# A change to a kernel

A Trainium2 kernel in raw Bass. Each change is traced through the code before it is run; then its result is given, and at the end why.

## The inputs

The reference program's inputs, by name, type and shape:

~~~text
x: float32 [384, 1024]
src: int32 [6528]
dst: int32 [6528]
edge_type_5: int32 [6528]
L0_gnn_edge_type_weights: float32 [4]
L0_gnn_wq: float32 [1024, 1024]
L0_gnn_bq: float32 [1024]
L0_gnn_wk: float32 [1024, 1024]
L0_gnn_bk: float32 [1024]
L0_gnn_wv: float32 [1024, 1024]
L0_gnn_bv: float32 [1024]
L0_gnn_wiq: float32 [1024, 1024]
L0_gnn_biq: float32 [1024]
L0_gnn_wik: float32 [1024, 1024]
L0_gnn_bik: float32 [1024]
L0_gnn_wiv: float32 [1024, 1024]
L0_gnn_biv: float32 [1024]
L0_gnn_wo: float32 [1024, 1024]
L0_gnn_bo: float32 [1024]
L0_ffn_clip_x: float32 [1]
L0_ffn_clip_down: float32 [1]
L0_ffn_w_gate: float32 [352, 1024]
L0_ffn_w_up: float32 [352, 1024]
L0_ffn_w_down: float32 [1024, 352]
~~~

## The kernel

This version passes the check below. Parts that the changes do not touch are left out, as marked.

~~~python
from contextlib import ExitStack
import concourse.bass as bass
from concourse import mybir
F32 = mybir.dt.float32
F32R = mybir.dt.float32r
BF16 = mybir.dt.bfloat16
F16 = mybir.dt.float16
I32 = mybir.dt.int32
ALU = mybir.AluOpType
ACT = mybir.ActivationFunctionType
X_AXIS = mybir.AxisListType.X
AXES = (X_AXIS, mybir.AxisListType.XY)
P = 128
N = 384
NT = N // P
C = 1024
KT = C // P
D = 64
HC = C // 2
E = 6528
EPS = 7
EC = 8 * EPS
ONE_HOT = (7, 6)
I_F = 352
I_TILES = [(0, P), (P, P), (2 * P, I_F - 2 * P)]
# ... lines 26 to 31 stand in the diff
MAGIC = 1.5 * 2.0 ** 23
NO_EDGE = -1e30
QMAX = 127.0
LN_EPS = 1e-5
SCALE = 1.0 / D ** 0.5
BIAS_V, BIAS_Q, BIAS_K, BIAS_IQ, BIAS_IK, BIAS_IV = (KT * i for i in range(6))
CODE_LOW = -108
def gnn_ffn(nc, x, weights, biases, bias_o, edge_cols, edge_rows, edge_w, clips,
            w_gate_up, w_down, key_rows, down_scale_row, out):
    with ExitStack() as ctx:
        def sb(name, shape, dt):
            return ctx.enter_context(nc.sbuf_tensor(name, shape, dt))
        def sem(name):
            return ctx.enter_context(nc.semaphore(name))
        X = sb("X", [P, NT, C], F32)
        XT = [sb(f"XT{i}", [P, KT, N], F32R) for i in range(2)]
        AT = [sb(f"AT{i}", [P, KT, N], F32R) for i in range(2)]
        QT = [sb(f"QT{i}", [P, KT, N], F32R) for i in range(2)]
        V2 = sb("V2", [P, NT, C], F32)
        stage = sb("stage", [P, STAGE, C], F32)
# ... lines 52 to 58 stand in the diff
        guT = sb("guT", [P, KT, 2 * I_F], BF16)
        wdT = sb("wdT", [P, IT, C], BF16)
        ident = sb("ident", [P, P], F32)
        wide = sb("wide", [P, 5 * P], BF16)
        tri = sb("tri", [P, P], BF16)
        iota = sb("iota", [P, N], F16)
        ones = sb("ones", [1, P], F32)
        bias = sb("bias", [P, 6 * KT], F32)
        edges = sb("edges", [P, 3, EC], I32)
# ... lines 68 to 74 left out
        clip = sb("clip", [P, 4, 2], F32)
        stats = sb("stats", [P, NT, 2, 6], F32)
        mv = sb("mv", [P, NT, 2], F32)
        rs = sb("rs", [P, 6, NT], F32)
        smx = sb("smx", [P, 4, 2 * NT], F32)
        wsc = sb("wsc", [P, 3, 2 * IT], F32)
        kinds = sb("kinds", [P, 4], F32)
        dsc = sb("dsc", [P, 4, KT], F32)
        ds_row = key_row[0:KT, :]
# ... lines 84 to 90 stand in the diff
        same = scratch[:, 2 * EPS * P:2 * EPS * P + EPS * P // 2].bitcast(BF16).rearrange("p (e j) -> p e j", e=EPS)
        onehot = scratch[:, 0:EPS * N].bitcast(BF16).rearrange("p (e s n) -> p e s n", e=EPS, s=2)
        gu_in = [V2[:, 0:2, HC:C], scratch[:, 0:C].rearrange("p (b c) -> p b c", b=2), V2[:, 0:2, 0:HC]]
        dn_in = [V2[:, 2, HC:HC + I_F], scratch[:, C:C + I_F], V2[:, 2, 0:I_F]]
        at = 2 * EPS * P + EPS * P // 2
        gu_q = scratch[:, at:at + C // 2].bitcast(BF16).rearrange("p (b c) -> p b c", b=2)
        dn_q = scratch[:, at + C // 2:at + C // 2 + I_F // 2].bitcast(BF16)
        SM = [scratch[:, h * NT * N:(h + 1) * NT * N].rearrange("p (t n) -> p t n", t=NT) for h in range(2)]
        mask = scratch[:, 2 * NT * N:3 * NT * N].rearrange("p (t n) -> p t n", t=NT)
        bo_bc = guT[:, :, :].rearrange("p k i -> p (k i)")[:, 0:2 * C].bitcast(F32)
        at = KT * N // 2
        xqT = scratch[:, 0:at].bitcast(BF16).rearrange("p (k n) -> p k n", k=KT)
        hq = scratch[:, at:at + IT * N // 2].bitcast(BF16).rearrange("p (i n) -> p i n", i=IT)
        at += IT * N // 2
        xq = [area.bitcast(BF16).rearrange("p (t c) -> p t c", t=NT)
              for area in (stage[:, 1, 0:NT * HC // 2], scratch[:, at:at + NT * HC // 2])]
        ds_bc = stage[:, 0, :]
        sig, hid = V2[:, :, 0:N], V2[:, :, HC:HC + N]
# ... lines 109 to 115 stand in the diff
            area, at_c = (QT, (c - RING) * C) if c < 7 else (AT, 0)
            return [area[i][:, :, :].rearrange("p k n -> p (k n)")[:, at_c:at_c + C] for i in range(2)]
        def xq_ps(b):
            return PS[:, 4 + b, :].bitcast(BF16)[:, 0:2 * N].rearrange("p (k n) -> p k n", k=2)
        stage_in = [sem(f"stage_in{i}") for i in range(STAGE)]
        w_high = sem("w_high")
        w_low = sem("w_low")
        w_used = sem("w_used")
# ... lines 124 to 134 left out
        t_full = sem("t_full")
        t_high = sem("t_high")
        t_low = sem("t_low")
        proj_high = sem("proj_high")
        proj_low = sem("proj_low")
# ... lines 140 to 145 left out
        oh_used = sem("oh_used")
        diag_ready = sem("diag_ready")
        code_full = sem("code_full")
        ffn_in = [sem(f"ffn_in{i}") for i in range(2)]
# ... lines 150 to 159 stand in the diff
        vp_seen = sem("vp_seen")
        vp_low = sem("vp_low")
        o_full = sem("o_full")
        o_high = sem("o_high")
        o_low = sem("o_low")
# ... lines 165 to 172 left out
        wo_full = sem("wo_full")
# ... lines 174 to 198 left out
            def step(self, ins):
                self.link(ins)
                self.join()
        block = ctx.enter_context(nc.Block())
        @block.sync
        def _(sp):
            def load(c, slot):
                sp.dma_start(stage[:, slot, :], weights[bass.ds(c, 1), :, :].rearrange("c p n -> p (c n)")
                             ).then_inc(stage_in[slot], 16)
            def load_ffn(i, j):
                slot = j % 2
                sp.wait_ge(ffn_q, 4 * i + (j + 1))
                buf = 2 if i == 0 and slot == 1 else slot
                if j < IT:
                    sp.dma_start(gu_in[buf], w_gate_up[bass.ds(IT * i + j, 1), :, :].rearrange(
                        "s p (b n) -> p (s b) n", b=2)
                                 ).then_inc(ffn_in[slot], 16)
                sp.dma_start(dn_in[buf], w_down[bass.ds(4 * i + j, 1), :, :].rearrange("s p n -> p (s n)")
                             ).then_inc(ffn_in[slot], 16)
            for t in (0, 2):
                sp.dma_start(X[:, t, :], x[t * P:(t + 1) * P, :]).then_inc(x_in[t], 16)
            for c in range(STAGE):
                load(c, c)
            def chunks(first, last):
                with sp.Fori(first // 2, last // 2) as i:
                    for j in range(2):
                        sp.wait_ge(w_low, 2 * i + (j - 1))
# ... lines 226 to 230 left out
            def keys_and_chunks(first, last):
                with sp.Fori(first, last) as i:
                    for j in range(2):
# ... lines 234 to 236 left out
                        sp.wait_ge(w_low, 2 * i + (j + 3))
                        load(2 * i + (j + 4), j)
            keys_and_chunks(0, 2)
            sp.wait_ge(t_full, KT)
# ... lines 241 to 244 left out
            for s in range(2, 8):
                sp.wait_ge(w_low, s + 9)
# ... lines 247 to 255 left out
            sp.wait_ge(w_low, CHUNKS - 1)
            sp.dma_start(ds_bc, down_scale_row.rearrange("(a n) -> a n", a=1).to_broadcast([P, C])
                         ).then_inc(dsbc_in, 16)
            for m in range(NT):
                for hf in range(2):
                    cs = slice(hf * HC, (hf + 1) * HC)
                    sp.wait_ge(y_out[hf], m + 1)
                    sp.dma_start(out[m * P:(m + 1) * P, cs], X[:, m, cs]).then_inc(out_done, 16)
            sp.wait_ge(out_done, 16 * 2 * NT)
        @block.gpsimd
        def _(pool):
            pool.memset(ident[:, :], 0.0).then_inc(consts, 1)
# ... lines 268 to 274 left out
            pool.affine_select(out=ident[:, :], in_=ident[:, :], compare_op=ALU.not_equal, fill=1.0,
                               base=0, pattern=[[-1, P]], channel_multiplier=1).then_inc(consts, 1)
            pool.affine_select(out=wide[:, 2 * P:3 * P], in_=wide[:, 2 * P:3 * P], compare_op=ALU.not_equal,
                               fill=1.0, base=0, pattern=[[-1, P]], channel_multiplier=1).then_inc(consts, 1)
            pool.affine_select(out=tri[:, :], in_=tri[:, :], compare_op=ALU.is_ge,
                               fill=0.0, base=-1, pattern=[[1, P]], channel_multiplier=-1).then_inc(consts, 1)
            pool.iota(iota_i, pattern=[[1, N]], base=0, channel_multiplier=0).then_inc(consts, 1)
            pool.iota(code_e[:, :], pattern=[[4, EC]], base=CODE_LOW + 127,
# ... lines 283 to 290 stand in the diff
                    pool.wait_ge(bc_in, 16)
                    pool.wait_ge(y_ready, NT)
                if c >= 2:
                    m, hf = (c - 2) // 2, c % 2
                    cs = slice(hf * HC, (hf + 1) * HC)
                    pool.tensor_tensor(X[:, m, cs], X[:, m, cs], bo_bc[:, cs], ALU.add).then_inc(bo_added, 1)
            with pool.Fori(0, 6) as i:
                for j in range(4):
                    low(4 * i + (CIV + j), j)
            for c in range(CPAIR, CPAIR + 4):
                low(c, c % RING)
            def spare_low(c):
                pool.wait_ge(w_high, c + 1)
# ... lines 304 to 326 stand in the diff
            for c in range(53, CHUNKS):
                spare_low(c)
            for t in range(0, 2 * NT, 2):
                pool.wait_ge(d_scaled, t + 1)
                pool.tensor_tensor(X[:, t // 2, 0:HC], X[:, t // 2, 0:HC], V2[:, t // 2, 0:HC], ALU.add
                                   ).then_inc(y_out[0], 1)
        @block.scalar
        def _(act):
            chain = Chain(act, act_chain)
            act.dma_start(X[:, 1, :], x[P:2 * P, :]).then_inc(x_in[1], 16)
            act.dma_start(edge_row[:, :, :], edge_rows).then_inc(edges_in, 16)
            act.dma_start(edges[:, :, :], edge_cols).then_inc(edges_in, 16)
            act.dma_start(bias[:, :], biases).then_inc(small_in, 16)
# ... lines 340 to 343 left out
            act.dma_start(bo_bc, bias_o.rearrange("(a n) -> a n", a=1).to_broadcast([P, C])).then_inc(bc_in, 16)
            act.wait_ge(consts, 10)
            chain.step(act.activation(rs[:, 4, :], kinds[:, 0:NT], ACT.Sqrt))
            def high(c2, c, slot):
                act.wait_ge(stage_in[slot % STAGE], 16 * (c2 + 1))
                act.wait_ge(w_used, c + 1)
                act.activation(ring[0][:, slot, :], stage[:, slot % STAGE, :], ACT.Copy).then_inc(w_high, 1)
            def spare_high(c):
                act.wait_ge(stage_in[c % STAGE], 16 * (c // 2 + 1))
                act.wait_ge(w_used, RING + (CO if c == CHUNKS - 1 else CO - 1))
                act.activation(wo_chunk(c - CO)[0], stage[:, c % STAGE, :], ACT.Copy).then_inc(w_high, 1)
            def t_take(tau, bank, dst):
                act.wait_ge(t_full, tau + 1)
                act.activation(dst, PS[:, bank, 0:N], ACT.Copy).then_inc(t_high, 1)
# ... lines 358 to 364 left out
            def early(dst, chunk0, bias0):
                with act.Fori(0, 2) as i:
                    for j in range(4):
                        high(2 * i + ((chunk0 + AHEAD + j) // 2), 4 * i + (chunk0 + AHEAD + j), (j + AHEAD) % RING)
                        act.wait_ge(w_used, 4 * i + (RING + chunk0 + j + 1))
                        act.activation(dst[0][:, bass.ds(4 * i + j, 1), :].rearrange("p k n -> p (k n)"),
                                       PS[:, PROJ + j % 2, 0:N], ACT.Identity,
                                       bias=bias[:, bass.ds(4 * i + (bias0 + j), 1)]).then_inc(proj_high, 1)
# ... lines 373 to 375 left out
            with act.Fori(0, 2) as i:
                for j in range(4):
                    high(2 * i + ((CIV + AHEAD + j) // 2), 4 * i + (CIV + AHEAD + j), (j + AHEAD) % RING)
                    if j == 3:
                        act.wait_ge(w_used, 4 * i + (RING + CIV + 4))
# ... lines 381 to 385 left out
                    if j < IT:
                        i0, iw = I_TILES[j]
                        act.activation(guT[:, :, bass.ds(I_F * i + i0, iw)], gu_ps[:, :, 0:iw], ACT.Copy)
                    for t, (_, iw) in enumerate(I_TILES):
                        ins = act.activation(wdT[0:iw, t, bass.ds(4 * P * i + j * P, P)], dn_ps[0:iw, t, :], ACT.Copy)
                    ins.then_inc(ffn_evac, 1)
            chain.step(act.activation(ew[:, 1, :], ew[:, 0, :], ACT.Abs))
            chain.step(act.activation(ew[:, 2, :], ew[:, 1, :], ACT.Exp, scale=-1.0))
            act.activation(ew[:, 3, :], ew[:, 2, :], ACT.Ln, bias=1.0).then_inc(soft_in, 1)
            act.activation(clip[:, 1, :], clip[:, 0, :], ACT.Exp, scale=-1.0).then_inc(soft_in, 1)
            early(QT, CQ, BIAS_Q)
# ... lines 397 to 464 stand in the diff
                act.wait_ge(var_ready, NT + m + 1)
                act.activation(rs[:, 1, m:m + 1], rs[:, 0, m:m + 1], ACT.Sqrt).then_inc(root_ready, 1)
                act.activation(V2[:, m, :], X[:, m, :], ACT.Identity, bias=nmean[:, m:m + 1]).then_inc(centred, 1)
            chain.step(act.activation(rs[:, 4, :], kinds[:, 0:NT], ACT.Sigmoid))
            act.wait_ge(centred, NT)
            act.wait_ge(x_scaled, 1)
            for hf in range(2):
                for m in range(NT):
                    half = V2[:, m, hf * HC:(hf + 1) * HC]
                    act.activation(half, half, ACT.Copy, scale=rs[:, 5, m:m + 1]).then_inc(t_ready, 1)
# ... lines 475 to 478 left out
            for i, (_, iw) in enumerate(I_TILES):
                act.wait_ge(gu_full, i + 1)
                act.activation(sig[0:iw, i, :], PS[0:iw, GATE[i], 0:N], ACT.Sigmoid,
                               scale=wsc[0:iw, 2, i:i + 1]).then_inc(sig_ready, 1)
            act.wait_ge(h_scale, 1)
            for i, (_, iw) in enumerate(I_TILES):
                act.activation(hid[0:iw, i, :], hid[0:iw, i, :], ACT.Copy,
                               scale=gmx[0:iw, 12:13]).then_inc(ht_ready, 1)
            act.wait_ge(dsbc_in, 16)
            act.activation(ds_bc, ds_bc, ACT.Copy, scale=gmx[:, 10:11]).then_inc(ds_scaled, 1)
        @block.tensor
# ... lines 490 to 496 stand in the diff
                for k in range(KT):
                    ins = pe.transpose(PS[:, k, m * P:(m + 1) * P], V2[:, m, k * P:(k + 1) * P], ident[:, :])
                    if m == NT - 1:
                        ins.then_inc(t_full, 1)
            def passes(outs, lhs, rhs, start, stop):
                for n, (a, b) in enumerate(((0, 0), (0, 1), (1, 0))):
                    ins = pe.matmul(outs, lhs[a], rhs[b], start=start and n == 0, stop=stop and n == 2,
                                    skip_group_check=True)
                return ins
            def begin(c, a):
                pe.wait_ge(w_low, c + 1)
                if a is not None:
                    pe.wait_ge(proj_low, a + 1)
            def part(slot, bank, src, ks, after=None, turned=False):
                w = [ring[i][:, slot, :].rearrange("p (k o) -> p k o", k=KT) for i in range(2)]
                for k in ks:
                    if turned:
                        pe.wait_ge(t_low, k + 3)
                    ins = passes(PS[:, PROJ + bank, 0:N], [w[i][:, k, :] for i in range(2)],
                                 [src[i][:, k, :] for i in range(2)], k == 0, k == KT - 1)
                    if after and k < KT - 1:
                        after(k)
                return ins
            def finish(ins):
                ins.then_inc(w_used, 1)
            def project(c, a, slot, src):
                begin(c, a)
                finish(part(slot, slot % 2, src, range(KT)))
            with pe.Fori(0, 2) as i:
                for j in range(4):
                    begin(4 * i + j, 4 * i + j)
                    pe.wait_ge(t_low, j + 3)
# ... lines 529 to 539 left out
            with pe.Fori(0, 2) as i:
                for j in range(4):
                    pe.wait_ge(w_low, 4 * i + (CIV + j + 1))
                    pe.wait_ge(proj_low, 2 * j + 4)
                    w = [ring[s][:, j, :].rearrange("p (k o) -> p k o", k=2) for s in range(2)]
                    for k2 in range(2):
                        k = 2 * j + k2
                        for m in range(NT):
                            if k == 0:
                                pe.wait_ge(acc_free, NT * i + (m + 1))
                                if m == 2:
                                    pe.wait_ge(proj_low, 7 + 2)
# ... lines 552 to 567 left out
            with pe.Fori(0, 2) as i:
                for j in range(4):
                    first = 2 * sum(ONE_HOT) * i + (sum(ONE_HOT) * (j // 2) + ONE_HOT[0] * (j % 2))
# ... lines 571 to 573 left out
                    finish(part(j, j % 2, XT, range(KT), lambda k: edge(first + k, k) if k < ONE_HOT[j % 2] else None))
            for s in range(NT):
                ins = pe.matmul(PS[:, ACC + s, 0:N], wide[:, 0:P], wide[:, 0:N], start=False, stop=True,
                                skip_group_check=True)
            ins.then_inc(code_full, 1)
            with pe.Fori(0, 2) as i:
                for j in range(4):
# ... lines 581 to 694 stand in the diff
            def reduce_max(n):
                row, all_rows = RED[n]
                for i in range(3):
                    pe.wait_ge(red_t, 3 * n + i + 1)
                    ins = pe.transpose(PS[0:1, row, i * P:(i + 1) * P], gmx[:, 4 * n + i:4 * n + i + 1], ident[:, :])
# ... lines 700 to 706 left out
            def turn_ints(k):
# ... lines 708 to 710 left out
                for k2 in range(2):
                    for m in range(NT):
                        cs = slice((k % 2 * 2 + k2) * P, (k % 2 * 2 + k2 + 1) * P)
# ... lines 714 to 733 left out
            for t in range(2 * NT):
                m, hf = t // 2, t % 2
                for i, (_, iw) in enumerate(I_TILES):
                    if t == 0:
                        pe.wait_ge(hq_ready, i + 1)
                    ins = pe.matmul(PS[:, DOWN[t], :], hq[0:iw, i, m * P:(m + 1) * P],
                                    wdT[0:iw, i, hf * HC:(hf + 1) * HC], start=(i == 0), stop=(i == IT - 1))
                ins.then_inc(d_full, 1)
        @block.vector
        def _(dve):
            chain = Chain(dve, dve_chain)
            dve.sem_inc(t_low, 2)
            dve.sem_inc(proj_low, 2)
            dve.sem_inc(acc_free, NT)
# ... lines 748 to 755 stand in the diff
                chain.join()
                chain.step(dve.bn_aggr(mv[:, m, :], stats[:, m, :, :].rearrange("p a b -> p (a b)")))
                dve.tensor_scalar(rs[:, 0, m:m + 1], mv[:, m, 1:2], LN_EPS, None, ALU.add).then_inc(var_ready, 1)
            def norm(n, m):
# ... lines 760 to 762 left out
                chain.step(dve.scalar_tensor_tensor(two, inv, v, root, ALU.mult, ALU.add))
                chain.step(dve.tensor_scalar(two, two, 0.5, None, ALU.mult))
                chain.step(dve.reciprocal(inv, two))
                dve.tensor_scalar(V2[:, m, :], X[:, m, :], mv[:, m, 0:1], inv,
                                  ALU.subtract, ALU.mult).then_inc(y_ready, 1)
# ... lines 768 to 774 left out
            dve.scalar_tensor_tensor(key_row[:, :], edge_row[:, 0, :], float(N), edge_row[:, 1, :],
                                     ALU.mult, ALU.add).then_inc(keys_made, 1)
            def t_rest(tau, bank, high, low):
                dve.wait_ge(t_high, tau + 1)
                dve.tensor_tensor(low, PS[:, bank, 0:N], high.bitcast(F32), ALU.subtract).then_inc(t_low, 1)
# ... lines 780 to 795 left out
            dve.tensor_scalar(diag[:, :], ident[:, :], 1.75 * 2.0 ** (CODE_LOW - 4), None,
                              ALU.mult).then_inc(diag_ready, 1)
            def tile_low(a, k, b, dst, col):
                dve.wait_ge(proj_high, a + 1)
                at_k = [dst[s][:, bass.ds(k, 1), :].rearrange("p k n -> p (k n)") for s in range(2)]
                dve.scalar_tensor_tensor(at_k[1], PS[:, PROJ + b, 0:N], bias[:, bass.ds(col, 1)],
                                         at_k[0].bitcast(F32), ALU.add, ALU.subtract).then_inc(proj_low, 1)
# ... lines 803 to 835 left out
            base = chain.n
# ... lines 837 to 886 left out
            base = chain.n
            with dve.Fori(0, 4) as w:
                chain.n = 2 * w + base
                tile_low(2 * w + 16, 2 * w, 0, AT, 2 * w + BIAS_K)
                chain.step(dve.tensor_scalar(SM[1], kind, kinds[:, bass.ds(w, 1)], ew[:, 5, bass.ds(w, 1)],
                                             ALU.is_equal, ALU.mult))
                tile_low(2 * w + 17, 2 * w + 1, 1, AT, 2 * w + (BIAS_K + 1))
                chain.step(dve.tensor_tensor(mask, mask, SM[1], ALU.add))
            chain.n = base + 8
            dve.wait_ge(ds_turned, 1)
# ... lines 897 to 972 stand in the diff
                row, all_rows = RED[n]
                dve.wait_ge(red_b, 2 * n + 1)
                dve.tensor_reduce(gmx[0:1, 8:9], PS[0:1, row, 0:3 * P], X_AXIS, ALU.max).then_inc(red_m, 1)
                dve.wait_ge(red_b, 2 * n + 2)
                chain.step(dve.tensor_tensor(gmx[:, 9 + n:10 + n], PS[:, all_rows, 0:1], clip[:, 2, n:n + 1], ALU.mult))
            most, least, over, under = (smx[:, c, :] for c in range(4))
            for m in range(NT):
                mean, inv = mv[:, m, 0:1], rs[:, 2, m:m + 1]
                for hf in range(2):
                    t = 2 * m + hf
# ... lines 983 to 989 stand in the diff
                        chain.link(dve.tensor_reduce(least[:, t:t + 1], X[:, m, cs], X_AXIS, ALU.min))
                chain.join()
                chain.step(dve.bn_aggr(mv[:, m, :], stats[:, m, :, :].rearrange("p a b -> p (a b)")))
                dve.tensor_scalar(nmean[:, m:m + 1], mean, -1.0, None, ALU.mult)
                dve.tensor_scalar(rs[:, 0, m:m + 1], mv[:, m, 1:2], LN_EPS, None, ALU.add).then_inc(var_ready, 1)
                if m == NT - 1:
                    chain.step(dve.tensor_reduce(least[:, t:t + 1], X[:, m, cs], X_AXIS, ALU.min))
# ... lines 997 to 1008 left out
                dve.tensor_tensor(gmx[:, m:m + 1], over[:, m:m + 1], inv, ALU.mult).then_inc(red_t, 1)
            greatest(0)
            chain.step(dve.reciprocal(gmx[:, 11:12], gmx[:, 9:10]))
            dve.tensor_scalar(rs[:, 5, :], rs[:, 2, :], gmx[:, 11:12], None, ALU.mult).then_inc(x_scaled, 1)
            dve.tensor_scalar(wsc[:, 2, :], wsc[:, 1, :], gmx[:, 9:10], 2.0, ALU.mult, ALU.mult).then_inc(scales_ready, 1)
# ... lines 1014 to 1016 left out
            for hf in range(2):
                for m in range(NT):
                    dve.wait_ge(t_ready, NT * hf + m + 1)
                    round_off(V2[:, m, hf * HC:(hf + 1) * HC], xq[hf][:, m, :]).then_inc(xq_ready, 1)
# ... lines 1021 to 1040 left out
            for t in range(2 * NT):
                m, cs = t // 2, slice(t % 2 * HC, (t % 2 + 1) * HC)
                dve.wait_ge(d_full, t + 1)
                dve.tensor_tensor(V2[:, m, cs], PS[:, DOWN[t], :], ds_bc[:, cs], ALU.mult).then_inc(d_scaled, 1)
                if t % 2:
                    dve.wait_ge(d_scaled, t + 1)
                    dve.tensor_tensor(X[:, m, cs], X[:, m, cs], V2[:, m, cs], ALU.add).then_inc(y_out[1], 1)
NAMES = ["x", "weights", "biases", "bias_o", "edge_cols", "edge_rows", "edge_w", "clips",
         "w_gate_up", "w_down"]
def layout(x, src, dst, edge_type_5, L0_gnn_edge_type_weights, L0_gnn_wq, L0_gnn_bq, L0_gnn_wk, L0_gnn_bk,
# ... lines 1051 to 1053 left out
    def tiles(w):
# ... lines 1055 to 1090 left out
~~~

## The check

Each version is built for the chip and then run in the instruction-level simulator with its race detector on. The run must end, and the outputs must be finite and agree with the reference within bounds. A version can fail by a data race, a semaphore race, a deadlock, NaN or inf, wrong values, a read of memory that it has not written, or a refusal by the build. The simulator fills memory that was never written with NaN and refuses most reads of bytes that still belong to an earlier tile. The race detector takes semaphore waits and drains, with what follows from them, as order. Queue order serves between TensorE's matmuls and transposes, except in the row-tile case below; on another engine it does not order a compute instruction's write after an earlier compute instruction's read, whatever the distance. It also counts as data races, when nothing orders them, two engines on one PSUM bank and 32-partition quadrant, reads included; two matmuls from different row tiles of one tiling mode into one bank and quadrant; and two Pool instructions in which different Q7 cores both read or both write the same 16 partitions, the cores being counted from each operand's start partition. A wait on an engine's compute instruction covers its earlier compute instructions. Most reads of SBUF or PSUM bytes last written under another tensor's name are refused, padding included.

## Change 1, to the kernel above

~~~diff
--- before.py
+++ after.py
@@ -26,6 +26,7 @@
 IT = len(I_TILES)
 RING = 4
 STAGE = 2
+PIECES = [slice(q * C // 4, (q + 1) * C // 4) for q in range(4)]
 CV, CIV, CQ, CK, CPAIR, CO = 0, 8, 16, 24, 32, 48
 CHUNKS = 56
 AHEAD = 2
@@ -52,7 +53,7 @@
         ring = [sb(f"ring{i}", [P, RING, C], F32R) for i in range(2)]
         scratch = sb("scratch", [P, 3 * NT * N], F32)
         PT = [[sb(f"PT{h}{i}", [P, NT, N], F32R) for i in range(2)] for h in range(2)]
-        Q2 = [sb(f"Q2{i}", [P, N], F32R) for i in range(2)]
+        Q2 = [[sb(f"Q2{b}{i}", [P, N], F32R) for i in range(2)] for b in range(2)]
         K2 = [sb(f"K2{i}", [P, N], F32R) for i in range(2)]
         ROWS = [slice(h * D, h * D + D) for h in range(2)]
         VA = [sb(f"VA{h}", [P, NT, P], F32R) for h in range(2)]
@@ -84,7 +85,11 @@
         gmx = sb("gmx", [P, 13], F32)
         nmean = sb("nmean", [P, NT], F32)
         PS = ctx.enter_context(nc.psum_tensor("PS", [P, 8, HC], F32))
-        PROJ, TPOSE, SCORE, OUT = 0, 2, 4, 6
+        PROJ, TPOSE, OUT = 0, 2, 1
+        def score_bank(p, h, m):
+            return 2 + h * NT + m if p < 7 else 2 + (2 * m + h) % 4
+        def turn_bank(p, h, m):
+            return 2 + h * NT + m if p < 7 else 2 + (h * NT + m) % 4
         ACC = 4
         INNER_V = (7, 6, 0)
         key_bc = scratch[:, 0:2 * EPS * P].rearrange("p (b e j) -> p b e j", b=2, e=EPS)
@@ -109,7 +114,7 @@
         iota_i = scratch[:, 3 * C:3 * C + N].bitcast(I32)
         gu_ps = PS[:, 2, :].bitcast(BF16).rearrange("p (k i) -> p k i", k=KT)
         dn_ps = PS[:, 3, :].bitcast(BF16)[:, 0:IT * P].rearrange("p (i o) -> p i o", i=IT)
-        WO, GATE, UP, DOWN, RED = (0, 4, 6), (0, 1, 2), (3, 6, 7), (0, 1, 2, 3, 6, 7), ((2, 3), (4, 5))
+        WO, GATE, UP, DOWN, RED = ((0, 6), (7, 4), (5, 2)), (0, 1, 2), (3, 6, 7), (0, 1, 2, 3, 6, 7), ((1, 3), (4, 5))
         def wo_chunk(c):
             if c < RING:
                 return [ring[i][:, c, :] for i in range(2)]
@@ -150,10 +155,10 @@
         ffn_q = sem("ffn_q")
         ffn_full = sem("ffn_full")
         ffn_evac = sem("ffn_evac")
-        s_full = sem("s_full")
+        s_full = [sem(f"s_full{h}") for h in range(2)]
         s_seen = sem("s_seen")
         s_free = sem("s_free")
-        nb_ready = sem("nb_ready")
+        greatest_in = sem("greatest_in")
         exp_done = sem("exp_done")
         p_ready = sem("p_ready")
         vp_high = sem("vp_high")
@@ -283,8 +288,10 @@
                       channel_multiplier=0).then_inc(consts, 1)
             def low(c, slot):
                 pool.wait_ge(w_high, c + 1)
-                pool.tensor_tensor(ring[1][:, slot, :], stage[:, slot % STAGE, :],
-                                   ring[0][:, slot, :].bitcast(F32), ALU.subtract).then_inc(w_low, 1)
+                for piece in PIECES:
+                    ins = pool.tensor_tensor(ring[1][:, slot, piece], stage[:, slot % STAGE, piece],
+                                             ring[0][:, slot, piece].bitcast(F32), ALU.subtract)
+                ins.then_inc(w_low, 1)
             for c in range(CIV):
                 low(c, c % RING)
                 if c == 2:
@@ -304,23 +311,24 @@
                 high, low_part = wo_chunk(c - CO)
                 pool.tensor_tensor(low_part, stage[:, c % STAGE, :], high.bitcast(F32), ALU.subtract).then_inc(w_low, 1)
             def pair_v(u):
-                pool.wait_ge(o_full, 2 * u + 1)
                 for h, r in enumerate(ROWS):
-                    pool.tensor_copy(VA[h][:, :, r], V2[:, :, bass.ds(u * P + h * D, D)]).then_inc(vp_high, 1)
-                for h, r in enumerate(ROWS):
-                    pool.wait_ge(vp_high, 2 * u + (h + 1))
+                    if u:
+                        pool.wait_ge(o_full, 2 * u + h - 1)
+                    pool.tensor_copy(VA[h][:, :, r], V2[:, :, u * P + h * D:u * P + h * D + D]).then_inc(vp_high, 1)
+                    pool.wait_ge(vp_high, 2 * u + h + 1)
                     pool.sem_inc(vp_seen, 1)
-                    pool.tensor_tensor(VA[h][:, :, ROWS[1 - h]], V2[:, :, bass.ds(u * P + h * D, D)],
+                    pool.tensor_tensor(VA[h][:, :, ROWS[1 - h]], V2[:, :, u * P + h * D:u * P + h * D + D],
                                        VA[h][:, :, r].bitcast(F32), ALU.subtract).then_inc(vp_low, 1)
             pair_v(0)
-            low(36, 0)
-            low(37, 1)
-            with pool.Fori(0, 3) as i:
-                for b in range(2):
-                    low(4 * i + (38 + 2 * b), (2 + 2 * b) % RING)
-                    low(4 * i + (39 + 2 * b), (3 + 2 * b) % RING)
-                    pair_v(2 * i + (b + 1))
+            for c in range(CPAIR + 4, 48):
+                low(c, c % RING)
+                if c % 2 == 0 and c >= 40:
+                    pair_v((c - 38) // 2)
+            low(48, 0)
+            pair_v(5)
+            low(49, 1)
             low(50, 2)
+            pair_v(6)
             low(51, 3)
             spare_low(52)
             pair_v(7)
@@ -397,68 +405,69 @@
             early(AT, CK, BIAS_K)
             def q_high(t):
                 act.wait_ge(w_used, 2 * t + (RING + CPAIR + 1))
-                act.activation(Q2[0][:, :], PS[:, PROJ, 0:N], ACT.Identity,
-                               bias=bias[:, bass.ds(t + BIAS_IQ, 1)]).then_inc(proj_high, 1)
+                act.activation(Q2[t % 2][0][:, :], PS[:, PROJ, 0:N], ACT.Identity,
+                               bias=bias[:, BIAS_IQ + t:BIAS_IQ + t + 1]).then_inc(proj_high, 1)
             def k_high(t):
                 act.wait_ge(w_used, 2 * t + (RING + CPAIR + 2))
-                act.activation(K2[0][:, :], PS[:, PROJ + 1, 0:N], ACT.Identity,
-                               bias=bias[:, bass.ds(t + BIAS_IK, 1)]).then_inc(proj_high, 1)
+                act.activation(K2[0][:, :], PS[:, PROJ + (t < 2), 0:N], ACT.Identity,
+                               bias=bias[:, BIAS_IK + t:BIAS_IK + t + 1]).then_inc(proj_high, 1)
             def exps(p, h):
-                act.wait_ge(nb_ready, 2 * p + (h + 1))
+                act.wait_ge(greatest_in, 2 * p + h + 1)
                 for m in range(NT):
-                    ins = act.activation(SM[h][:, m, :], SM[h][:, m, :], ACT.Exp, scale=SCALE,
-                                         bias=smx[:, 1, h * NT + m:h * NT + m + 1],
+                    ins = act.activation(SM[h][:, m, :], SM[h][:, m, :], ACT.Exp, scale=-1.0,
+                                         bias=smx[:, 0, h * NT + m:h * NT + m + 1],
                                          accum_out=smx[:, 2, h * NT + m:h * NT + m + 1])
                 ins.then_inc(exp_done, 1)
             def o_take(u, h):
                 r = slice(h * D, h * D + D)
-                act.wait_ge(o_full, 2 * u + (h + 2))
-                act.activation(XT[0][r, bass.ds(u, 1), :].rearrange("p k n -> p (k n)"), PS[r, OUT + h, 0:N],
-                               ACT.Identity, bias=bias[r, bass.ds(u + BIAS_IV, 1)]).then_inc(o_high, 1)
-            def probs_high(u, first, last):
-                for n in range(first, last):
-                    t_take(6 * u + (8 + n), TPOSE + n % 2, PT[n // NT][0][:, n % NT, :])
-            high(17, 34, 2)
+                act.wait_ge(o_full, 2 * u + h + 1)
+                act.activation(XT[0][r, u, :], PS[r, OUT, 0:N], ACT.Identity,
+                               bias=bias[r, BIAS_IV + u:BIAS_IV + u + 1]).then_inc(o_high, 1)
+            def probs_high(u, h):
+                for m in range(NT):
+                    t_take(6 * u + (KT + h * NT + m), turn_bank(u, h, m), PT[h][0][:, m, :])
+            def pair_high(c):
+                high(c // 2, c, c % RING)
+            pair_high(34)
             q_high(0)
-            high(17, 35, 3)
+            pair_high(35)
             k_high(0)
-            high(18, 36, 0)
-            exps(0, 0)
+            pair_high(36)
             q_high(1)
-            exps(0, 1)
-            probs_high(0, 0, 2)
-            high(18, 37, 1)
-            def pair(u, half, c, slot):
-                probs_high(u, 2, 4)
-                k_high(u + 1)
-                probs_high(u, 4, 6)
-                high(half, c, slot)
-                o_take(u, 0)
-                high(half, c + 1, slot + 1)
+            for u in range(-1, 5):
+                if u >= 0:
+                    o_take(u, 0)
                 exps(u + 1, 0)
-                q_high(u + 2)
                 exps(u + 1, 1)
-                probs_high(u + 1, 0, 2)
-                o_take(u, 1)
-            with act.Fori(0, 3) as i:
-                for b in range(2):
-                    pair(2 * i + b, 2 * i + (19 + b), 4 * i + (38 + 2 * b), (2 + 2 * b) % RING)
-            high(25, 50, 2)
-            probs_high(6, 2, 4)
+                k_high(u + 2)
+                if u >= 0:
+                    o_take(u, 1)
+                probs_high(u + 1, 0)
+                probs_high(u + 1, 1)
+                pair_high(39 + 2 * u)
+                pair_high(40 + 2 * u)
+                q_high(u + 3)
+            o_take(5, 0)
+            pair_high(49)
+            exps(6, 0)
+            exps(6, 1)
             k_high(7)
-            probs_high(6, 4, 6)
-            high(25, 51, 3)
+            o_take(5, 1)
+            probs_high(6, 0)
+            probs_high(6, 1)
+            pair_high(50)
+            pair_high(51)
             o_take(6, 0)
+            exps(7, 0)
+            exps(7, 1)
             spare_high(52)
-            exps(7, 0)
+            o_take(6, 1)
             spare_high(53)
-            exps(7, 1)
-            probs_high(7, 0, 2)
-            o_take(6, 1)
+            probs_high(7, 0)
+            probs_high(7, 1)
             spare_high(54)
-            probs_high(7, 2, 6)
+            o_take(7, 0)
             spare_high(55)
-            o_take(7, 0)
             o_take(7, 1)
             chain.step(act.activation(rs[:, 4, :], kinds[:, 0:NT], ACT.Sqrt))
             for m in range(NT):
@@ -490,7 +499,6 @@
         def _(pe):
             pe.sem_inc(w_used, RING)
             pe.sem_inc(oh_used, EPS)
-            pe.sem_inc(o_full, 1)
             pe.wait_ge(consts, 10)
             for m in range(NT):
                 pe.wait_ge(y_ready, m + 1)
@@ -581,114 +589,109 @@
                     project(4 * i + (CK + j), 4 * i + (16 + j), j, XT)
             pe.wait_ge(ffn_evac, 8 + 1)
             pe.transpose(PS[0:KT, TPOSE, 0:P], dsc[:, 1, :], ident[:, :]).then_inc(ds_turned, 1)
-            def score(p, m):
-                pe.wait_ge(s_free, 6 * p + (2 * m + 2))
-                for n, (a, b) in enumerate(((0, 0), (0, 1), (1, 0))):
-                    for h, r in enumerate(ROWS):
-                        ins = pe.matmul(PS[:, SCORE + h, 0:N], Q2[a][r, m * P:(m + 1) * P], K2[b][r, :],
-                                        start=n == 0, stop=n == 2)
-                        if n == 2:
-                            ins.then_inc(s_full, 1)
-            def turn_probs(u, h, m):
-                if m == 0:
-                    pe.wait_ge(p_ready, 2 * u + (h + 1))
-                pe.wait_ge(t_low, 6 * u + (8 + 3 * h + m + 1))
-                for n in range(NT):
-                    ins = pe.transpose(PS[:, TPOSE + (h * NT + m) % 2, n * P:(n + 1) * P],
-                                       SM[h][:, n, m * P:(m + 1) * P], ident[:, :])
-                ins.then_inc(t_full, 1)
+            def score(p, tiles):
+                for m in tiles:
+                    for n, (a, b) in enumerate(((0, 0), (0, 1), (1, 0))):
+                        for h, r in enumerate(ROWS):
+                            ins = pe.matmul(PS[:, score_bank(p, h, m), 0:N], Q2[p % 2][a][r, m * P:(m + 1) * P],
+                                            K2[b][r, :], start=n == 0, stop=n == 2)
+                            if n == 2:
+                                ins.then_inc(s_full[h], 1)
+            def turn_probs(u, h):
+                pe.wait_ge(p_ready, 2 * u + h + 1)
+                for m in range(NT):
+                    if u == 7 and (h, m) > (1, 0):
+                        pe.wait_ge(t_low, 2 + KT + 6 * u + m)
+                    for n in range(NT):
+                        ins = pe.transpose(PS[:, turn_bank(u, h, m), n * P:(n + 1) * P],
+                                           SM[h][:, n, m * P:(m + 1) * P], ident[:, :])
+                    ins.then_inc(t_full, 1)
             def weigh(u, h):
-                pe.wait_ge(vp_low, 2 * u + (h + 1))
-                pe.wait_ge(t_low, 6 * u + (8 + 3 * h + 3 + 2))
-                pe.wait_ge(o_low, 2 * u + (h + 1))
+                pe.wait_ge(vp_low, 2 * u + h + 1)
+                if u or h:
+                    pe.wait_ge(o_low, 2 * u + h)
+                pe.wait_ge(t_low, 2 + KT + 6 * u + NT * (h + 1))
                 for m in range(NT):
                     for s in range(2):
-                        ins = pe.matmul(PS[:, OUT + h, 0:N], VA[h][:, m, :], PT[h][s][:, m, :],
+                        ins = pe.matmul(PS[:, OUT, 0:N], VA[h][:, m, :], PT[h][s][:, m, :],
                                         start=(m, s) == (0, 0), stop=(m, s) == (NT - 1, 1))
                 ins.then_inc(o_full, 1)
+            def pair_part(c, ks, bank=0):
+                return part(c % RING, bank, QT if c % 2 == 0 else AT, ks)
+            def pair_project(c, bank=0):
+                finish(pair_part(c, range(KT), bank))
             project(32, 24, 0, QT)
             project(33, 25, 1, AT)
             begin(34, 26)
-            part(2, 0, QT, range(0, 6))
-            pe.wait_ge(proj_low, 26 + 2)
-            score(0, 0)
-            part(2, 0, QT, range(6, 7))
-            score(0, 1)
-            finish(part(2, 0, QT, range(7, 8)))
-            score(0, 2)
-            project(35, 27, 3, AT)
-            turn_probs(0, 0, 0)
-            turn_probs(0, 0, 1)
-            def pair(u, c0, slot0):
-                a0 = 2 * u + 28
-                begin(c0, a0)
-                part(slot0, 0, QT, range(0, 4))
-                turn_probs(u, 0, 2)
-                turn_probs(u, 1, 0)
-                part(slot0, 0, QT, range(4, 6))
-                turn_probs(u, 1, 1)
-                turn_probs(u, 1, 2)
-                finish(part(slot0, 0, QT, range(6, 8)))
-                weigh(u, 0)
-                pe.wait_ge(proj_low, a0 + 2)
-                score(u + 1, 0)
-                begin(c0 + 1, a0 + 1)
-                part(slot0 + 1, 1, AT, range(0, 1))
-                score(u + 1, 1)
-                part(slot0 + 1, 1, AT, range(1, 2))
-                score(u + 1, 2)
-                part(slot0 + 1, 1, AT, range(2, 6))
+            pair_part(34, range(0, 6))
+            pe.wait_ge(proj_low, 2 + 26)
+            score(0, range(NT))
+            finish(pair_part(34, range(6, 8)))
+            begin(35, 27)
+            pair_project(35, 1)
+            turn_probs(0, 0)
+            turn_probs(0, 1)
+            begin(36, 28)
+            pair_project(36)
+            pe.wait_ge(proj_low, 2 + 28)
+            weigh(0, 0)
+            for u in range(5):
+                pe.wait_ge(proj_low, 2 + 2 * u + 28)
+                pe.wait_ge(t_low, 2 + KT + 6 * u + 6)
+                score(u + 1, range(NT))
+                begin(37 + 2 * u, 2 * u + 30)
+                pair_project(37 + 2 * u)
                 weigh(u, 1)
-                finish(part(slot0 + 1, 1, AT, range(6, 8)))
-                turn_probs(u + 1, 0, 0)
-                turn_probs(u + 1, 0, 1)
-            with pe.Fori(0, 3) as i:
-                for b in range(2):
-                    pair(2 * i + b, 4 * i + (36 + 2 * b), 2 * b)
-            def output(m, hf, j):
-                w = [chunk[:, :].rearrange("p (k o) -> p k o", k=2) for chunk in wo_chunk(4 * hf + j)]
-                if m == 0:
-                    pe.wait_ge(w_low, CO + 4 * hf + j + 1)
-                    pe.wait_ge(o_low, 4 * (j + 1) + 2)
-                for k2 in range(2):
-                    k = 2 * j + k2
-                    ins = passes(PS[:, WO[m] + hf, :], [XT[i][:, k, m * P:(m + 1) * P] for i in range(2)],
-                                 [w[i][:, k2, :] for i in range(2)], k == 0, k == KT - 1)
-                if j == 3:
-                    ins.then_inc(wo_full, 1)
-            pe.wait_ge(proj_low, 39 + 2)
-            output(0, 0, 0)
-            turn_probs(6, 0, 2)
-            turn_probs(6, 1, 0)
-            output(0, 0, 1)
-            turn_probs(6, 1, 1)
-            turn_probs(6, 1, 2)
+                turn_probs(u + 1, 0)
+                turn_probs(u + 1, 1)
+                begin(38 + 2 * u, 2 * u + 31)
+                pair_project(38 + 2 * u)
+                weigh(u + 1, 0)
+            def output(m, hf, js):
+                for j in js:
+                    w = [chunk[:, :].rearrange("p (k o) -> p k o", k=2) for chunk in wo_chunk(4 * hf + j)]
+                    if m == 0 or (m, hf) == (1, 0):
+                        pe.wait_ge(w_low, CO + 4 * hf + j + 1)
+                        pe.wait_ge(o_low, 4 * (j + 1))
+                    for k2 in range(2):
+                        k = 2 * j + k2
+                        ins = passes(PS[:, WO[m][hf], :], [XT[i][:, k, m * P:(m + 1) * P] for i in range(2)],
+                                     [w[i][:, k2, :] for i in range(2)], k == 0, k == KT - 1)
+                    if j == 3:
+                        ins.then_inc(wo_full, 1)
+            pe.wait_ge(proj_low, 2 + 38)
+            pe.wait_ge(t_low, 2 + KT + 6 * 6)
+            score(6, range(NT))
+            begin(47, 40)
+            pair_project(47)
+            weigh(5, 1)
+            turn_probs(6, 0)
+            turn_probs(6, 1)
+            pe.wait_ge(proj_low, 2 + 40)
+            output(0, 0, (0, 1))
             weigh(6, 0)
-            pe.wait_ge(proj_low, 40 + 2)
-            score(7, 0)
-            score(7, 1)
-            score(7, 2)
+            pe.wait_ge(t_low, 2 + KT + 6 * 7)
+            score(7, (0, 1))
+            output(0, 0, (2,))
+            pe.wait_ge(s_free, 2)
+            score(7, (2,))
             weigh(6, 1)
-            output(0, 0, 2)
-            output(0, 1, 0)
-            turn_probs(7, 0, 0)
-            turn_probs(7, 0, 1)
-            output(1, 0, 0)
-            turn_probs(7, 0, 2)
-            turn_probs(7, 1, 0)
-            output(0, 1, 1)
-            turn_probs(7, 1, 1)
-            turn_probs(7, 1, 2)
+            output(0, 1, (0, 1))
+            turn_probs(7, 0)
+            output(1, 0, (0,))
+            turn_probs(7, 1)
+            output(1, 0, (1,))
             weigh(7, 0)
-            output(1, 0, 1)
+            output(1, 0, (2,))
+            output(0, 1, (2,))
             weigh(7, 1)
-            output(0, 1, 2)
-            output(0, 0, 3)
-            output(0, 1, 3)
-            for m in range(1, NT):
-                for hf in range(2):
-                    for j in range(2 if (m, hf) == (1, 0) else 0, 4):
-                        output(m, hf, j)
+            output(1, 1, (0, 1, 2))
+            output(0, 0, (3,))
+            output(0, 1, (3,))
+            output(1, 0, (3,))
+            output(1, 1, (3,))
+            output(2, 0, range(4))
+            output(2, 1, range(4))
             def keep_clock(n):
                 for _ in range(n):
                     pe.matmul(PS[:, 0, 0:N], wide[:, 0:P], wide[:, 0:N], start=True, stop=True)
@@ -748,8 +751,6 @@
             dve.sem_inc(key_used, 2)
             dve.sem_inc(ffn_q, 2)
             dve.sem_inc(ffn_evac, 1)
-            dve.sem_inc(s_free, 2)
-            dve.sem_inc(o_low, 2)
             def moments(m):
                 for g in range(2):
                     chain.link(dve.bn_stats(stats[:, m, g, :], X[:, m, g * HC:(g + 1) * HC]))
@@ -897,76 +898,63 @@
             dve.tensor_copy(ds_row[:, :], PS[0:KT, TPOSE, 0:P]).then_inc(ds_made, 1)
             def q_low(t):
                 dve.wait_ge(proj_high, 2 * t + 25)
-                dve.scalar_tensor_tensor(Q2[1][:, :], PS[:, PROJ, 0:N], bias[:, bass.ds(t + BIAS_IQ, 1)],
-                                         Q2[0][:, :].bitcast(F32), ALU.add, ALU.subtract).then_inc(proj_low, 1)
+                dve.scalar_tensor_tensor(Q2[t % 2][1][:, :], PS[:, PROJ, 0:N], bias[:, BIAS_IQ + t:BIAS_IQ + t + 1],
+                                         Q2[t % 2][0][:, :].bitcast(F32), ALU.add, ALU.subtract).then_inc(proj_low, 1)
             def k_low(t):
                 dve.wait_ge(proj_high, 2 * t + 26)
-                dve.scalar_tensor_tensor(K2[1][:, :], PS[:, PROJ + 1, 0:N], bias[:, bass.ds(t + BIAS_IK, 1)],
+                dve.scalar_tensor_tensor(K2[1][:, :], PS[:, PROJ + (t < 2), 0:N], bias[:, BIAS_IK + t:BIAS_IK + t + 1],
                                          K2[0][:, :].bitcast(F32), ALU.add, ALU.subtract).then_inc(proj_low, 1)
-            def masked(p, m):
-                for h in range(2):
-                    dve.wait_ge(s_full, 6 * p + (2 * m + h + 1))
+            def masked(p, h, tiles):
+                for m in tiles:
+                    dve.wait_ge(s_full[h], NT * p + m + 1)
                     dve.sem_inc(s_seen, 1)
-                    dve.tensor_tensor_reduce(SM[h][:, m, :], PS[:, SCORE + h, 0:N], mask[:, m, :], 1.0, -3e38,
-                                             ALU.add, ALU.max, smx[:, 0, h * NT + m:h * NT + m + 1]
-                                             ).then_inc(s_free, 1)
-            def negate(p):
-                dve.wait_ge(s_free, 6 * p + (6 + 2))
-                for h in range(2):
-                    hs = slice(h * NT, (h + 1) * NT)
-                    dve.tensor_scalar(smx[:, 1, hs], smx[:, 0, hs], -SCALE, None, ALU.mult).then_inc(nb_ready, 1)
+                    ins = dve.tensor_tensor_reduce(SM[h][:, m, :], PS[:, score_bank(p, h, m), 0:N], mask[:, m, :],
+                                                   -SCALE, 3e38, ALU.add, ALU.min,
+                                                   smx[:, 0, h * NT + m:h * NT + m + 1])
+                    if (p, m) == (7, 0):
+                        ins.then_inc(s_free, 1)
+                    if m == NT - 1:
+                        ins.then_inc(greatest_in, 1)
             def normalise(p, h):
                 hs = slice(h * NT, (h + 1) * NT)
-                dve.wait_ge(exp_done, 2 * p + (h + 1))
+                dve.wait_ge(exp_done, 2 * p + h + 1)
                 chain.step(dve.reciprocal(smx[:, 3, hs], smx[:, 2, hs]))
                 for m in range(NT):
                     ins = dve.tensor_scalar(SM[h][:, m, :], SM[h][:, m, :], smx[:, 3, h * NT + m:h * NT + m + 1],
                                             None, ALU.mult)
                 ins.then_inc(p_ready, 1)
             def o_rest(u, h):
-                r = slice(h * D, h * D + D)
-                at_u = [XT[s][r, bass.ds(u, 1), :].rearrange("p k n -> p (k n)") for s in range(2)]
-                dve.wait_ge(o_high, 2 * u + (h + 1))
-                chain.step(dve.scalar_tensor_tensor(at_u[1], PS[r, OUT + h, 0:N], bias[r, bass.ds(u + BIAS_IV, 1)],
-                                                    at_u[0].bitcast(F32), ALU.add, ALU.subtract))
-                dve.tensor_tensor(at_u[1], PS[ROWS[1 - h], OUT + h, 0:N], at_u[1].bitcast(F32), ALU.add
+                r = ROWS[h]
+                dve.wait_ge(o_high, 2 * u + h + 1)
+                chain.step(dve.scalar_tensor_tensor(XT[1][r, u, :], PS[r, OUT, 0:N], bias[r, BIAS_IV + u:BIAS_IV + u + 1],
+                                                    XT[0][r, u, :].bitcast(F32), ALU.add, ALU.subtract))
+                dve.tensor_tensor(XT[1][r, u, :], PS[ROWS[1 - h], OUT, 0:N], XT[1][r, u, :].bitcast(F32), ALU.add
                                   ).then_inc(o_low, 1)
+            def probs_low(u, h):
+                for m in range(NT):
+                    t_rest(6 * u + (KT + h * NT + m), turn_bank(u, h, m), PT[h][0][:, m, :], PT[h][1][:, m, :])
             q_low(0)
             k_low(0)
-            masked(0, 0)
-            masked(0, 1)
-            masked(0, 2)
-            negate(0)
-            normalise(0, 0)
             q_low(1)
-            normalise(0, 1)
-            def probs_low(u, first, last):
-                for n in range(first, last):
-                    t_rest(6 * u + (8 + n), TPOSE + n % 2, PT[n // NT][0][:, n % NT, :], PT[n // NT][1][:, n % NT, :])
-            probs_low(0, 0, 2)
-            def pair(u, proj=True):
-                probs_low(u, 2, 4)
-                k_low(u + 1)
-                probs_low(u, 4, 6)
-                masked(u + 1, 0)
-                masked(u + 1, 1)
-                masked(u + 1, 2)
-                negate(u + 1)
-                o_rest(u, 0)
+            for u in range(-1, 7):
+                if u < 6:
+                    masked(u + 1, 0, range(NT))
+                    masked(u + 1, 1, range(NT))
+                else:
+                    for h, tiles in ((0, (0, 1)), (1, (0,)), (0, (2,)), (1, (1, 2))):
+                        masked(7, h, tiles)
+                if u >= 0:
+                    o_rest(u, 0)
                 normalise(u + 1, 0)
-                if proj:
-                    q_low(u + 2)
                 normalise(u + 1, 1)
-                probs_low(u + 1, 0, 2)
-                o_rest(u, 1)
-            base = chain.n
-            with dve.Fori(0, 3) as i:
-                for b in range(2):
-                    chain.n = 8 * i + (base + 4 * b)
-                    pair(2 * i + b)
-            chain.n = base + 24
-            pair(6, False)
-            probs_low(7, 2, 6)
+                if u < 6:
+                    k_low(u + 2)
+                if u >= 0:
+                    o_rest(u, 1)
+                probs_low(u + 1, 0)
+                probs_low(u + 1, 1)
+                if u < 5:
+                    q_low(u + 3)
             o_rest(7, 0)
             o_rest(7, 1)
             def greatest(n):
@@ -983,7 +971,7 @@
                     cs = slice(hf * HC, (hf + 1) * HC)
                     dve.wait_ge(wo_full, t + 1)
                     dve.sem_inc(s_seen, 1)
-                    chain.step(dve.tensor_tensor_reduce(X[:, m, cs], PS[:, WO[m] + hf, :], X[:, m, cs], 1.0, -3e38,
+                    chain.step(dve.tensor_tensor_reduce(X[:, m, cs], PS[:, WO[m][hf], :], X[:, m, cs], 1.0, -3e38,
                                                         ALU.add, ALU.max, most[:, t:t + 1]))
                     chain.link(dve.bn_stats(stats[:, m, hf, :], X[:, m, cs]))
                     if t < 2 * NT - 1:
~~~

### Trace

1. Hunks in order.
 - PIECES: four 256-column slices.
 - Q2 becomes two pairs.
 - Banks: OUT=1, with score_bank and turn_bank over 2..7 (2..5 for pair 7).
 - WO becomes ((0,6),(7,4),(5,2)). RED[0] becomes (1,3).
 - Semaphores: s_full is split per head and greatest_in replaces nb_ready.
 - Pool: `low` in four pieces, pair_v waits per head, order unrolled.
 - ACT: exps with scale -1, new order.
 - PE: o_full's initial increment goes, score/turn/weigh/output are reordered.
 - DVE: initial s_free and o_low go, masked uses -SCALE and min, negate goes, loop unrolled.

2. Space. Q2 grows by 3072 bytes. Printed tensors: X 12288, XT+AT+QT 73728, V2 12288, stage 8192, ring 32768, scratch 13824, PT 18432, Q2 6144, K2 3072, VA 3072, guT 11264, wdT 6144, constants, bias and edges 4192. Sum 205408. The small printed statistics add about 650. The Trainium skill's SBUF page leaves about 208 KiB = 212992 usable, so about 6.9 KB remains for the left-out lines. They hold, among others, rows of 128 words (key_row, edge_row) and EC columns (code_e), likely a few KB. It likely fits; the exact total cannot be formed.

3. `low`: only the last piece increments w_low. Do the first three count as done? A wait on an engine's compute instruction covers its earlier compute instructions. The pieces are disjoint and start on the same partitions, so no Q7 cross-core overlap arises.

4. Start of PE. Can score(0) enter banks 2..7? It follows `pe.wait_ge(proj_low, 2 + 26)`, k_low(0) done. On DVE that follows the ds_row copy from bank 2 and the mask work on ACC. Banks 2 and 3 of the FFN preparation were covered by ffn_evac >= 9. Bank 7's earlier evacuation is in left-out lines, from a much earlier phase.

5. Chunk 35 goes to bank 1 (k1, t=1, `PROJ + (t < 2)` = 1); k0 left bank 1 by proj_low 28. Chunk 36 goes to bank 0 after proj_low 29, q1 out. Then weigh(0,0) writes bank 1: the preceding wait for 30 means tiles 0..27, so k_low(1) is done.

6. Loop u=0. Waits proj_low 30 and t_low 16 (2+8+6: all pair-0 probabilities read), then score(1). begin(37,30) waits 31: tile 28 = q2 has left bank 0. k2 is read from bank 0 (t=2), matching. weigh(0,1) waits o_low 1. turn_probs(1,0) waits p_ready 3, issued after masked(1,0) and masked(1,1), so all six score banks are read. begin(38,31) waits 32: k2 out. weigh(1,0) waits o_low 2. Middle u=2: 34, t_low 28, begin(41,34) waits 35 (tile 32 = q4). Last u=4: 38, t_low 40, begin(46,39) waits 40 (tile 37 = k6). All consistent.

7. Q2 and K2 rewrites. q_high(2) waits w_used 41 (chunk 36), after score(0) on PE, the last reader of Q2[0]. q_high(7) waits chunk 46, after score(5). k_high(1) waits chunk 35, after score(0); k_high(7) waits chunk 47, after score(6). The low parts wait on proj_high.

8. Could VA be overwritten early? pair_v(1), h=0 waits o_full 1 = weigh(0,0), h=1 waits 2 = weigh(0,1); for u=7 these are 13 and 14. Dropping the initial increment matches the new `2 * u + h - 1`. Pool's own earlier reads are covered through vp_low and PE.

9. PT: t_take for turn_probs(u,0) needs t_full issued after weigh(u-1,1); the old PT readers are finished. PT low follows t_high. SM[h]: masked(u+1) waits s_full, after turn_probs(u) on PE.

10. Statistics. smx row 0 is rewritten after exp_done was waited for; row 2 after greatest_in, issued after the older reciprocal; row 3 is rewritten after exp_done of the new pair, which ACT issued after a later DVE increment. The same-engine write-after-read is thus ordered through ACT.

11. Arithmetic. Is the sign change sound? With the scale applied to (score+mask), SM = -SCALE(s+mask), the minimum is minus the scaled maximum, and ACT gives exp(-SM + min), the old exponent; the ScalarE page states func(scale*in+bias). A masked entry gives 1.25e29, finite and under the 3e38 start, and exp gives 0. The printed lines do not define the operand order of tensor_tensor_reduce; other uses have scale 1.0.

12. Circular waits in the loop? weigh(1,0) needs pair_v(1), behind low(40). ACT's pair_high(40) ends iteration 0, after probs_high(1,1), whose transposes PE has issued, and needs w_used 41 = chunk 36. PE chunk 38 needs pair_high(38), iteration -1. At u=4, weigh(5,0) needs low(48): pair_high(48) needs chunk 44. No cycle.

13. Tail. score(6) waits 40 (k6) and t_low 46. Chunk 47 waits 41. weigh(5,1) needs o_rest(5,0), after masked(6). output(0,0) in bank 0 follows proj_low 42, k7 out. Its w_low 50 needs pair_high(49), before exps(6). weigh(6,0) needs low(50), after probs_high(6,1): its turns are issued.

14. score(7,(0,1)) uses banks 2,3,4,5 after t_low 52. The third tile reuses 2 and 3 after s_free 2. DVE's order (0,(0,1)),(1,(0,)) yields 2 before it needs tile 2. Heads stay on even and odd banks, so no two row tiles share one.

15. weigh(6,1) needs o_low 13 from o_take(6,0), placed before exps(7). output(0,1,(0,1)) needs w_low 54: spare_low(53) follows pair_v(7), which needs o_full 14 = weigh(6,1), already issued. ACT reaches spare_high(53) after o_take(6,1). It closes.

16. turn_probs(7): banks 2,3,4, then 5,2,3. Reuses wait t_low 53 and 54. output(1,0) uses bank 7 and output(0,1) bank 6, free since t_low 52. Bank 4 for output(1,1) follows weigh(7,0)'s t_low 55; banks 5 and 2 follow t_low 58. weigh(7,1) waits o_low 15; ACT has o_take(7,0) right after spare_high(54), which PE does not block. w_low 56 needs spare_high(55), before o_take(7,1).

17. wo_full increments come in order t=0..5. Outputs without waits, (1,1) and m=2, use chunks and o_low already waited for. RED rows 1 and 3 are outside all WO banks, so an early red_t cannot collide with a residual read. keep_clock writes bank 0, already WO[0]'s hf 0 bank; its call sites are left out.

18. Weighing. No race, cycle or stale read follows from the printed lines. The riskiest new access is the score(7) third tile in banks 2 and 3, closed by `pe.wait_ge(s_free, 2)`; next is weigh(0,0) in bank 1, closed by `pe.wait_ge(proj_low, 2 + 28)`. Remaining doubts are the scale's place in the fused reduce and left-out lines. The forecast is a pass.

Verdict before the run: it passes the check (chance of passing: 82 in 100).

### Result

The version passed the check. It also gave the right result on a Trainium2 chip.

## Why change 1 passed

A near version failed with a data race:

~~~text
PsumBankConflict: PSUM bank conflict (core 0): PE WRITE(PS) and the earlier Activation READ(PS) both use PSUM bank 0, partitions 0-31, and nothing orders them: the earlier instruction is Activation instruction #139 and engine PE is only synchronized with Activation instructions through #137.
Prior Instruction I-1122 : ACT Activation wait:S[w_used]>=41 out=[dt.float32r@Q200_set:[[384, 128], [1, 384]]] in=[dt.float32@PS_set:[[4096, 128], [1, 384]], dt.float32@bias_set+26:[[48, 128], [1, 1]], 1, 0] func=ActivationFunctionType.Identity  update:S[proj_high]++1
[cut]
~~~

From that version to this one (the hunks that bear on the fault; one other is left out):

~~~diff
--- before.py
+++ after.py
@@ -640,13 +640,12 @@
                 pe.wait_ge(t_low, 2 + KT + 6 * u + 6)
                 score(u + 1, range(NT))
-                begin(37 + 2 * u, 2 * u + 28)
+                begin(37 + 2 * u, 2 * u + 30)
                 pair_project(37 + 2 * u)
                 weigh(u, 1)
                 turn_probs(u + 1, 0)
                 turn_probs(u + 1, 1)
-                if u < 5:
-                    begin(38 + 2 * u, 2 * u + 29)
-                    pair_project(38 + 2 * u)
-                    weigh(u + 1, 0)
+                begin(38 + 2 * u, 2 * u + 31)
+                pair_project(38 + 2 * u)
+                weigh(u + 1, 0)
             def output(m, hf, js):
                 for j in js:
@@ -664,10 +663,10 @@
             pe.wait_ge(t_low, 2 + KT + 6 * 6)
             score(6, range(NT))
-            begin(47, 38)
+            begin(47, 40)
             pair_project(47)
             weigh(5, 1)
             turn_probs(6, 0)
             turn_probs(6, 1)
-            pe.wait_ge(proj_low, 2 + 40 - 1)
+            pe.wait_ge(proj_low, 2 + 40)
             output(0, 0, (0, 1))
             weigh(6, 0)
@@ -906,6 +905,6 @@
                 dve.scalar_tensor_tensor(K2[1][:, :], PS[:, PROJ + (t < 2), 0:N], bias[:, BIAS_IK + t:BIAS_IK + t + 1],
                                          K2[0][:, :].bitcast(F32), ALU.add, ALU.subtract).then_inc(proj_low, 1)
-            def masked(p, h):
-                for m in range(NT):
+            def masked(p, h, tiles):
+                for m in tiles:
                     dve.wait_ge(s_full[h], NT * p + m + 1)
                     dve.sem_inc(s_seen, 1)
@@ -939,6 +938,10 @@
             q_low(1)
             for u in range(-1, 7):
-                masked(u + 1, 0)
-                masked(u + 1, 1)
+                if u < 6:
+                    masked(u + 1, 0, range(NT))
+                    masked(u + 1, 1, range(NT))
+                else:
+                    for h, tiles in ((0, (0, 1)), (1, (0,)), (0, (2,)), (1, (1, 2))):
+                        masked(7, h, tiles)
                 if u >= 0:
                     o_rest(u, 0)
~~~

The likeliest break is PSUM bank 0. From t = 2 on, `PROJ + (t < 2)` puts the k projections there beside the q projections, so each chunk needs its immediate predecessor out. Formerly q and k alternated banks, and waiting for the tile two back was enough.

Tile n has left once `proj_low` is n+3. Chunk 36 gives q2, tile 28. `begin(37 + 2 * u, 2 * u + 30)` at u = 0 waits for 31. That increment comes from `q_low(2)`, which waited for `proj_high` 29, so ACT's read is covered as well.

The near version's `2 * u + 28` waited only for 29, and the preceding wait for 30 reached only k1. The message names ACT's read with `w_used` >= 41 and bias column 26, which is `q_high(2)` on bank 0. The PE write is not named; it is likely chunk 37's first matmul.

Chunk 38 (wait 30, needing 32) and chunk 47 (wait 39, needing 41) had the same gap there, not run. The skill page gives the hardware rule: two engines on one bank and quadrant collide.

`masked(7, h, tiles)` closes a separate hang, not run: DVE would wait for head 0's tile 2 while PE waits for `s_free` 2, whose second increment belongs to head 1.

The trace in hindsight. Step 6 decided it: `begin(37,30)` waits 31, "tile 28 = q2 has left bank 0", with the u = 2 and u = 4 counts also right (35 for q4, 40 for k6). Step 14 closed the `s_free` order correctly. One slip, in step 12: "ACT's pair_high(40) ends iteration 0"; `q_high(3)` follows it. That call waits for `w_used` 43, chunk 38, which PE issues before `weigh(1,0)`, so no cycle arises. Step 2 guessed the left-out tensors and step 4 left bank 7's earlier evacuation to unseen lines; step 11 left open where the fused reduce applies its scale. The accepted build settles the space, the pass the simulator's view of bank 7, and the right values on both simulator and chip the scale.

To carry over. When a change moves alternating PSUM projections into one bank, recount each write's wait so that it covers the immediately preceding tile's last reader on every engine. When a score tile reuses a bank inside one pair, check that the reader's order releases that bank before it waits for the tile.
